# A change to a kernel

A Trainium2 kernel in raw Bass. Each change is traced through the code before it is run; then its result is given, and at the end why.

## The inputs

From the reference program:

~~~python
kernel_name = 'mk_decoder_postln_d1_seqx_r8_4dee4f'
~~~

The reference program's inputs, by name, type and shape:

~~~text
x: float32 [16, 56, 128]
ctx_768: float32 [16, 1500, 96]
L0_attn_in_proj_w: float32 [128, 288]
L0_attn_conv_w: float32 [4, 1, 288]
L0_attn_conv_b: float32 [288]
L0_attn_theta: float32 [1, 1, 32, 4, 4]
L0_attn_decay_slopes: float32 [28]
L0_attn_anchor_slopes: float32 [4]
L0_attn_score_scale: float32 [32]
L0_attn_deriv_logits: float32 [3]
L0_attn_norm_scale: float32 [32]
L0_attn_W_re: float32 [16, 4]
L0_attn_W_im: float32 [16, 4]
L0_attn_out_proj_w: float32 [128, 128]
L0_xattn_Wq: float32 [128, 128]
L0_xattn_bq: float32 [128]
L0_xattn_Wk: float32 [96, 128]
L0_xattn_bk: float32 [128]
L0_xattn_Wv: float32 [96, 128]
L0_xattn_bv: float32 [128]
L0_ffn_Wr: float32 [8, 128]
L0_ffn_br: float32 [8]
L0_ffn_W1: float32 [8, 512, 128]
L0_ffn_b1: float32 [8, 512]
L0_ffn_W2: float32 [8, 128, 512]
L0_ffn_b2: float32 [8, 128]
L0_ffn_gamma: float32 [128]
L0_ffn_beta: float32 [128]
~~~

## The kernel

This version passes the check below. Parts that the changes do not touch are left out, as marked.

~~~python
from contextlib import ExitStack
from math import log, pi, sqrt
import numpy as np
import concourse.bass as bass
from concourse import mybir
ALU = mybir.AluOpType
ACT = mybir.ActivationFunctionType
AX = mybir.AxisListType
F32 = mybir.dt.float32
F16 = mybir.dt.float16
U32 = mybir.dt.uint32
B, L, D = 16, 56, 128
K, H, M = 32, 4, 4
TAPS = 4
SK, DC = 1500, 96
E, F = 8, 512
T = B * L
HALVES = 2
HB = B // HALVES
HW = HB * L
PAIRS = B // 2
PT = 2 * L
PPH = PAIRS // HALVES
GAP = 64
GT = GAP + L
KP, KC = 125, 12
KR = 128
SN = 500
SB = SK // SN
# ... lines 30 to 32 left out
MAGIC = 1.5 * 2.0 ** 23
TURN = 6.283185
# ... lines 35 to 41 stand in the diff
    at, n = {}, 0
    for name, width in names:
        at[name] = (n, n + width)
        n += width
    return at, n
class Own:
    def __init__(self, eng, sem):
        self.eng, self.sem, self.base, self.n = eng, sem, 0, 0
    def turn(self, base):
        self.base, self.n = base, 0
    def mark(self, ins):
        ins.then_inc(self.sem, 1)
        self.n += 1
        return self.base + self.n
    def need(self, value):
        self.eng.wait_ge(self.sem, value)
def decoder_kernel(nc, x_T, x_tok, ctx, ctx_T, first, conv_w, small, w_1, w_2, out):
    with ExitStack() as stack:
        def sb(name, shape, dt=F32):
            return stack.enter_context(nc.sbuf_tensor(name, shape, dt))
        def sem(name):
            return stack.enter_context(nc.semaphore(name))
        bank = stack.enter_context(nc.psum_tensor("bank", [128, 8, 512], F32))
# ... lines 65 to 69 left out
        def par(name, rows=128):
            a, b = at1[name] if name in at1 else at2[name]
            return (first_sb if name in at1 else small_sb)[0:rows, a:b]
        ident = par("ident")
        w_conv = sb("w_conv", [128, 3, TAPS, D])
        w_blk = sb("w_blk", [128, 2 * M, D])
        w_rin = sb("w_rin", [128, 2 * M, H])
        time_w = sb("time_w", [128, L])
        reset = sb("reset", [128, M * HW])
        cst = sb("cst", [128, 4])
        sp = sb("sp", [128, 4])
# ... lines 81 to 91 stand in the diff
        turned_late = sb("turned_late", [128, 2 * T])
        x2T = turned_late[:, 0:T]
# ... lines 94 to 99 stand in the diff
        ph_0 = sb("ph_0", [128, M, HW])
        pc_0 = sb("pc_0", [128, M, HW])
        ph = [ph_0[:], turned_late[:, 0:M * HW].rearrange("p (m w) -> p m w", m=M)]
        pc = [pc_0[:], rows_late[:, 0:M * HW].rearrange("p (m w) -> p m w", m=M)]
        work = max((2 * M + 1) * HW, FC * PAIRS * HT)
        terms = sb("terms", [128, work])
        sums = sb("sums", [128, work])
        squares = sb("squares", [128, 2 * M * HW])
        y_gated = sb("y_gated", [128, HALVES, HW])
# ... lines 109 to 116 stand in the diff
        den = sb("den", [GT, 2])
        rden = sb("rden", [GT, 2])
        res = sb("res", [PT, D])
        x2_now = sb("x2_now", [PT, D])
        stat = sb("stat", [PT, PAIRS, 6])
# ... lines 122 to 128 stand in the diff
        w1l = sb("w1l", [128, 2, F], F16)
        w2h = sb("w2h", [128, 2, FC, D], F16)
        w2l = sb("w2l", [128, 2, FC, D], F16)
# ... lines 132 to 151 left out
        s_par = sem("small_params_loaded")
        s_xtok = sem("x_tokens_loaded")
        s_ctx = [sem(f"ctx_loaded_{s}") for s in range(2)]
        s_ctxT = [sem(f"ctxT_loaded_{s}") for s in range(2)]
# ... lines 156 to 160 left out
        s_xv = sem("values_read")
        s_sc = sem("scores_read")
        s_warm = sem("ones_for_warming")
# ... lines 164 to 166 left out
        s_sd = sem("small_dve")
        s_gate = sem("gate_read")
        s_phase = sem("phase_reduced")
# ... lines 170 to 173 left out
        s_re = sem("re_sums_done")
        s_ims = sem("im_sums_done")
        s_sq = sem("squares_done")
        s_blk = sem("group_weights_ready")
        s_y = sem("y_done")
        s_ss = sem("square_sums_done")
        s_v = sem("variance_ready")
        s_f = sem("factor_ready")
        s_yg = sem("y_gated_ready")
        s_o = sem("mix_out_done")
        s_var = sem("mix_variance_ready")
        s_rstd = sem("mix_rstd_ready")
        s_x1 = sem("x1_ready")
        s_x1t = sem("x1_turned")
# ... lines 188 to 195 stand in the diff
        a_res, a_rstd, a_x2 = sem("attended_stats_ready"), sem("attend_rstd_ready"), sem("x2_ready")
        a_x2t, a_x2T, a_x2s = sem("x2_turned"), sem("x2T_ready"), sem("x2_split")
# ... lines 198 to 212 left out
        s_store = sem("stored")
        block = stack.enter_context(nc.Block())
# ... lines 215 to 226 stand in the diff
            sp_.dma_start(first_sb[:], first).then_inc(s_in, 16)
            def taps(g):
                sp_.dma_start(convw_sb[:, g].rearrange("p k n -> p (k n)"),
                              conv_w[g * TAPS * D:(g + 1) * TAPS * D].partition_broadcast(128)).then_inc(s_cw[g], 16)
# ... lines 231 to 273 left out
            for half in range(HALVES):
# ... lines 275 to 278 left out
                sp_.dma_start(out[:, w, :], x1[:, w, :]).then_inc(s_store, 16)
            sp_.wait_ge(s_store, 16 * HALVES)
        @block.tensor
        def _(pe):
            def keep_warm(n, to=O_BANK[0]):
                for _ in range(n):
                    mm = pe.matmul(bank[:, to, 0:HW // 2], reset[:, 0:D], reset[:, 0:HW // 2], start=True,
# ... lines 286 to 292 stand in the diff
                pe.wait_ge(s_convw, (VALUE, SCORE, GATE).index(g) + 1)
                for k in range(TAPS):
                    mm = pe.matmul(bank[:, Z[c, g], 0:HW], w_conv[:, g, k, :],
                                   xpad[:, HB * c:HB * (c + 1), k:k + L], start=(k == 0), stop=(k == TAPS - 1))
# ... lines 297 to 304 stand in the diff
                    mm = pe.matmul(bank[:, Y_BANK[c], 0:HW], w_blk[:, j, :], sums[:, j * HW:(j + 1) * HW],
                                   start=(j == 0), stop=(j == 2 * M - 1))
                mm.then_inc(s_y, 1)
            def group_squares(c, first, last):
                for j in range(first, last):
# ... lines 310 to 316 stand in the diff
            def project_out(c):
                pe.wait_ge(s_yg, c + 1)
                for j in range(PPH):
# ... lines 320 to 428 stand in the diff
                    mm = pe.matmul(bank[:, n % 4, 0:HW], w[:, s, f * 128:(f + 1) * 128],
                                   x[:, c * HW:(c + 1) * HW], start=(k == 0), stop=(k == 2))
                mm.then_inc(m_l1, 1)
            def outs(e, s, n, last=False):
# ... lines 433 to 449 left out
                if last:
                    mm.then_inc(m_last, 1)
                elif n % 2:
                    mm.then_inc(m_l2, 1)
            def logits(i):
                return pe.matmul(bank[0:PT, 4, i * E:(i + 1) * E], x2T[:, i * PT:(i + 1) * PT], par("w_r"),
                                 start=True, stop=True)
            pe.wait_ge(m_wl, 1)
# ... lines 458 to 481 stand in the diff
                hidden(0, 0, n)
            pe.wait_ge(m_rw, 1)
            for i in range(PAIRS):
                mm = pe.transpose(bank[0:E, 4 + i // PPH, (i % PPH) * PT:(i % PPH + 1) * PT], rw[:, i, :],
                                  ident[0:PT, 0:PT])
            mm.then_inc(m_rt, 1)
            keep_warm(3, 7)
            for i in range(PAIRS):
                if i % PPH == 0:
                    pe.wait_ge(m_rwT, i // PPH + 1)
# ... lines 492 to 521 left out
        def _(act):
# ... lines 523 to 533 left out
            def read_values(c):
                act.wait_ge(s_z, Z[c, VALUE] + 1)
                nc.scalar.activation(xv[:, c, :], bank[:, Z[c, VALUE], 0:HW], ACT.Identity,
                                     bias=par("conv_b")[:, 0:1]).then_inc(s_xv, 1)
# ... lines 538 to 545 left out
            def read_gates(c):
                act.wait_ge(s_z, Z[c, GATE] + 1)
                gr = own.mark(nc.scalar.activation(xg[:, c, :], bank[:, Z[c, GATE], 0:HW], ACT.Identity,
                                                   bias=par("conv_b")[:, 1:2]))
                own.need(gr)
                nc.scalar.activation(gate[:, c, :], xg[:, c, :], ACT.Tanh, scale=0.5).then_inc(s_gate, 1)
            def angles(c):
                act.wait_ge(s_xv, c + 1)
                for k in range(2):
                    for m in (2 * k, 2 * k + 1):
                        ins = nc.scalar.activation(ph[c][:, m, :], xv[:, c, :], ACT.Identity, scale=theta_t[:, m:m + 1])
                    ins.then_inc(s_angle, 1)
            def cosines(c):
                for k in range(2):
                    m = slice(2 * k, 2 * k + 2)
                    act.wait_ge(s_phase, 2 * c + k + 1)
                    a = own.mark(nc.scalar.activation(pc[c][:, m, :], ph[c][:, m, :], ACT.Abs))
                    own.need(a)
                    nc.scalar.activation(pc[c][:, m, :], pc[c][:, m, :], ACT.Sin, scale=-TURN,
                                         bias=cst[:, C_HALFPI:C_HALFPI + 1]).then_inc(s_cos, 1)
            def sines(c):
                for k in range(2):
                    m = slice(2 * k, 2 * k + 2)
# ... lines 569 to 578 stand in the diff
                own.need(a)
                nc.scalar.activation(sc[:, c, :], sc[:, c, :], ACT.Exp, scale=-0.5,
                                     bias=cst[:, C_FACTOR:C_FACTOR + 1]).then_inc(s_f, 1)
            def inv_std(own_, var, tmp, to, done):
# ... lines 583 to 664 stand in the diff
                    act.wait_ge(m_b1, e + 1)
                act.wait_ge(m_l1, 8 * e + n + 1)
# ... lines 667 to 669 left out
            def relu_again(e, s, n, wait=True):
# ... lines 671 to 673 left out
                nc.scalar.activation(hid[:, n % 4, :], bank[:, n % 4, 0:HW], ACT.Relu, scale=1.0 / WS,
                                     bias=b1_now[:, s, f:f + 1]).then_inc(m_relu, 1)
# ... lines 676 to 735 left out
        def _(dve):
# ... lines 737 to 759 left out
            V.tensor_scalar(sp[:, 3:4], sp[:, 3:4], -1.0, None, ALU.mult).then_inc(s_sd, 1)
            V.tensor_tensor(sbias[:], par("conv_b")[:, 2:3], par("score_scale"), ALU.mult).then_inc(s_sd, 1)
# ... lines 762 to 768 left out
            fold(SCORE)
            fold(GATE)
# ... lines 771 to 786 stand in the diff
                V.tensor_scalar(sc[:, c, :], sc[:, c, :], 20.0, -20.0, ALU.min, ALU.max).then_inc(s_score, 1)
            def gates(c):
                dve.wait_ge(s_gate, c + 1)
                own.mark(V.scalar_tensor_tensor(gate[:, c, :], gate[:, c, :], 1.0, xg[:, c, :], ALU.add, ALU.mult))
# ... lines 791 to 813 left out
            def cos_terms(c, k):
                dve.wait_ge(s_cos, 2 * c + k + 1)
                dve.wait_ge(s_poly, c + 1)
                return own.mark(V.tensor_tensor(terms[:, k * W2:(k + 1) * W2].rearrange("p (m w) -> p m w", m=2),
                                                pc[c][:, 2 * k:2 * k + 2, :],
                                                poly[c].unsqueeze(1).broadcast_to([128, 2, HW]), ALU.mult))
            def sin_terms(c, k):
                dve.wait_ge(s_sin, 2 * c + k + 1)
                at = W + k * W2
                return own.mark(V.tensor_tensor(terms[:, at:at + W2].rearrange("p (m w) -> p m w", m=2),
                                                ph[c][:, 2 * k:2 * k + 2, :],
                                                poly[c].unsqueeze(1).broadcast_to([128, 2, HW]), ALU.mult))
# ... lines 826 to 847 stand in the diff
                                             ALU.max, ALU.mult))
                own.need(a)
                return own.mark(V.tensor_tensor(sc[:, c, :], sc[:, c, :], sc[:, c, :], ALU.mult))
            def split(which, e, s, turn, own_):
                raw = w_raw[:, s, which, :]
                high, low = ((w1h[:, s, :], w1l[:, s, :]),
                             (w2h[:, s].rearrange("p f d -> p (f d)"), w2l[:, s].rearrange("p f d -> p (f d)")))[which]
                dve.wait_ge(s_w[2 * which + s], turn)
                a = own_.mark(V.tensor_scalar(high, raw, WS, None, ALU.mult))
                own_.need(a)
                V.scalar_tensor_tensor(low, raw, WS, high, ALU.mult, ALU.subtract).then_inc(m_wl, 1)
            def variance(c):
                dve.wait_ge(s_ss, c + 1)
                own.need(dens[c])
                V.scalar_tensor_tensor(sc[:, c, :], bank[:, SS_BANK[c], 0:HW], 1.0 / (2 * H * M), sc[:, c, :],
                                       ALU.mult, ALU.add).then_inc(s_v, 1)
            def gated(c):
# ... lines 865 to 986 stand in the diff
                w = slice(c * PPH, (c + 1) * PPH)
                V.tensor_tensor(hl[:, s, f, w, 0:PT], hid[:, n % 4, :].rearrange("p (j t) -> p j t", j=PPH),
                                hh[:, s, f, w, 0:PT], ALU.subtract).then_inc(m_hl, 1)
            def add_outs(e, s, half):
                dve.wait_ge(m_l2, 2 * e + half + 3)
                dve.wait_ge(m_acc, 2 * e + half + 3)
                for j in range(PPH):
                    i = half * PPH + j
                    ins = V.scalar_tensor_tensor(acc[:, i, :], bank[0:PT, 4 + 2 * s + half, j * D:(j + 1) * D],
                                                 rws[:, i, bass.ds(e, 1)], acc[:, i, :], ALU.mult, ALU.add)
                ins.then_inc(m_acc, 1)
# ... lines 998 to 1004 stand in the diff
            weight_own = Own(dve, mo_v)
# ... lines 1006 to 1012 left out
            V.tensor_tensor(tsm[:, 0, :], top[:, :, 1], top[:, :, 0], ALU.subtract).then_inc(m_e, 1)
# ... lines 1014 to 1166 left out
def kernel(x, ctx_768, L0_attn_in_proj_w, L0_attn_conv_w, L0_attn_conv_b, L0_attn_theta, L0_attn_decay_slopes,
# ... lines 1168 to 1173 left out
    def f32(a):
        return np.asarray(a)
# ... lines 1176 to 1186 left out
    w_ri = np.concatenate([f32(L0_attn_W_re).reshape(H, M, H), f32(L0_attn_W_im).reshape(H, M, H)], axis=1)
    ns = f32(L0_attn_norm_scale).reshape(2, H, M).transpose(1, 0, 2).reshape(H, 2 * M)
    small = {
# ... lines 1190 to 1196 left out
        "norm_scale": np.tile(ns, (K, 1)),
        "w_ri": np.tile(w_ri.reshape(H, 2 * M * H), (K, 1)),
# ... lines 1199 to 1205 stand in the diff
        "w_r": f32(L0_ffn_Wr).T,
        "b_r": rows(L0_ffn_br),
# ... lines 1208 to 1233 left out
~~~

## The check

Each version is built for the chip and then run in the instruction-level simulator with its race detector on. The run must end, and the outputs must be finite and agree with the reference within bounds. A version can fail by a data race, a semaphore race, a deadlock, NaN or inf, wrong values, a read of memory that it has not written, or a refusal by the build. The simulator fills memory that was never written with NaN and refuses most reads of bytes that still belong to an earlier tile. The race detector takes semaphore waits and drains, with what follows from them, as order. Queue order serves between TensorE's matmuls and transposes, except in the row-tile case below; on another engine it does not order a compute instruction's write after an earlier compute instruction's read, whatever the distance. It also counts as data races, when nothing orders them, two engines on one PSUM bank and 32-partition quadrant, reads included; two matmuls from different row tiles of one tiling mode into one bank and quadrant; and two Pool instructions in which different Q7 cores both read or both write the same 16 partitions, the cores being counted from each operand's start partition. A wait on an engine's compute instruction covers its earlier compute instructions. Most reads of SBUF or PSUM bytes last written under another tensor's name are refused, padding included.

## Change 1, to the kernel above

~~~diff
--- before.py
+++ after.py
@@ -35,7 +35,7 @@
 LN_EPS = 1e-5
 V_DOWN = 20
 FIRST = [("w_in", 3 * D), ("conv_b", 3), ("theta", M), ("slope", 1), ("dist", L), ("score_scale", 1), ("deriv", 3)]
-SMALL = [("norm_scale", 2 * M), ("w_ri", 2 * M * H), ("group_mask", D), ("ident", D), ("w_out", D), ("w_q", D),
+SMALL = [("norm_scale", 2 * M), ("w_ri", 2 * M * H), ("group_mask", D), ("ident", D), ("w_out", D), ("w_qT", D),
          ("b_q", 1), ("w_k", DC + 1), ("w_v", D), ("w_r", E), ("b_r", E), ("gamma", D), ("beta", D), ("b_1", E * FC),
          ("b_2", D), ("iota", E)]
 def places(names):
@@ -81,11 +81,10 @@
         dsm = sb("dsm", [128, 12])
         theta_t = sb("theta_t", [128, M])
         sbias = sb("sbias", [128, 1])
-        qbias = sb("qbias", [128, 1])
+        qkbias = sb("qkbias", [DC + 1, 1])
         xpad = sb("xpad", [128, B, L + TAPS - 1])
         xtok = sb("xtok", [PT, PAIRS, D])
         x1 = sb("x1", [PT, PAIRS, D])
-        x1T = sb("x1T", [128, T])
         rows_late = sb("rows_late", [128, 2 * PAIRS * D])
         x2 = rows_late[0:PT, 0:PAIRS * D].rearrange("p (i d) -> p i d", i=PAIRS)
         x2b = rows_late[0:PT, PAIRS * D:].rearrange("p (i d) -> p i d", i=PAIRS)
@@ -94,6 +93,7 @@
         x2h = turned_late[:, T:T + T // 2].bitcast(F16)
         x2l = turned_late[:, T + T // 2:].bitcast(F16)
         xv = sb("xv", [128, HALVES, HW])
+        x1T = xv[:].rearrange("p c w -> p (c w)")
         xg = sb("xg", [128, HALVES, HW])
         sc = sb("sc", [128, HALVES, HW])
         gate = sb("gate", [128, HALVES, HW])
@@ -109,8 +109,8 @@
         poly = [sb("poly_0", [128, HW])[:], y_gated[:, 1, :]]
         ctx_slot = sb("ctx_slot", [KR, 2, 2, KC, DC])
         ctxT_slot = sb("ctxT_slot", [DC + 1, 2, 2, SK])
-        q_sb = sb("q_sb", [128, PT])
-        qk_sb = sb("qk_sb", [DC + 1, PT])
+        w_qk = sb("w_qk", [128, DC + 1])
+        qk_all = sb("qk_all", [DC + 1, T + GAP - L])
         neg_max = sb("neg_max", [128, 1])
         u_sb = sb("u_sb", [GT, DC + 1])
         uT_sb = sb("uT_sb", [DC + 1, PT])
@@ -122,7 +122,12 @@
         mv = sb("mv", [PT, PAIRS, 2])
         lnv = sb("lnv", [PT, PAIRS])
         rstd = sb("rstd", [PT, PAIRS])
+        attend_rstd = sb("attend_rstd", [PT, 1])
+        attend_lnv = sb("attend_lnv", [PT, 1])
+        attend_mv = sb("attend_mv", [PT, 2])
+        attend_stat = sb("attend_stat", [PT, 6])
         exp_sb = [squares[0:GT, s * SK:(s + 1) * SK] for s in range(2)]
+        squares_at = [squares[:], terms[:, 0:2 * M * HW]]
         expT_sb = ph_0[0:KP].rearrange("p m w -> p (m w)")[:, 0:KC * GT].rearrange("p (c q) -> p c q", c=KC)
         w_raw = sb("w_raw", [128, 2, 2, F])
         w1h = sb("w1h", [128, 2, F], F16)
@@ -188,8 +193,10 @@
         s_x1T = sem("x1T_ready")
         own_v, own_a = sem("vector_own"), sem("scalar_own")
         loop_v, loop_a, loop_g = sem("vector_attend_own"), sem("scalar_attend_own"), sem("gpsimd_attend_own")
-        a_q, a_qsb, a_qk, a_qksb = sem("q_done"), sem("q_read"), sem("qk_done"), sem("qk_read")
+        a_wqk, a_wqksb = sem("folded_query_weights_done"), sem("folded_query_weights_read")
+        a_qk, a_qksb = sem("qk_done"), sem("qk_read")
         a_s, a_max, a_exp, a_t = sem("scores_done"), sem("max_done"), sem("weights_done"), sem("weights_turned")
+        a_et0, s_yc = sem("first_turned_read"), sem("last_y_read")
         a_et, a_pv, a_u = sem("turned_read"), sem("context_sum_done"), sem("context_sum_read")
         a_ut, a_utsb, a_r = sem("context_sum_turned"), sem("context_sum_turned_read"), sem("values_done")
         a_vr, a_rden = sem("values_read_off_psum"), sem("inverse_sum_ready")
@@ -215,12 +222,16 @@
         VALUE, GATE, SCORE = range(3)
         Z_ORDER = [(0, VALUE), (0, SCORE), (1, VALUE), (1, SCORE), (0, GATE), (1, GATE)]
         Z = {cg: n for n, cg in enumerate(Z_ORDER)}
-        Y_BANK, SS_BANK, O_BANK, T_BANK = (6, 4), (7, 5), (3, 6), (6, 6)
+        Y_BANK, SS_BANK, O_BANK = (6, 7), (7, 7), (3, 7)
+        X1_PARTS = (range(0, 1), range(1, PPH), range(PPH, PAIRS))
+        T_BANK, QK_BANK = (4, 3, 7), (6, 5, 7)
+        SUM_BANK, TURN_BANK = 5, 6
         def part(e, n):
             return (n % FC, n // FC) if isinstance(e, int) and e in (0, E - 1) else (n // HALVES, n % HALVES)
         LAST_BANK = (6, 7, 0, 1)
         LAST_QUARTERS = tuple(range(2 * q, 2 * q + 2) for q in range(4))
         LAST_PARTS = (range(0, 2), range(2, PPH), range(PPH, PAIRS))
+        THIRD_BANK = [3 if i < PPH + 1 else 7 for i in range(PAIRS)]
         C_EPS, C_HALFPI, C_FACTOR, C_ONE = range(4)
         @block.sync
         def _(sp_):
@@ -286,7 +297,7 @@
                                    stop=True)
                 return mm
             pe.wait_ge(s_warm, 1)
-            keep_warm(4).then_inc(s_warm, 1)
+            keep_warm(7).then_inc(s_warm, 1)
             for c, g in Z_ORDER:
                 if g == VALUE:
                     pe.wait_ge(s_xT[c], 16)
@@ -297,8 +308,6 @@
                 mm.then_inc(s_z, 1)
             def group_sums(c, n):
                 pe.wait_ge(s_blk, 1)
-                if c and n == 0:
-                    pe.wait_ge(s_gate, 2)
                 for j in range(n * M, n * M + M):
                     if j % 2 == 0:
                         pe.wait_ge((s_re, s_ims)[n], 2 * c + (j % M) // 2 + 1)
@@ -310,7 +319,7 @@
                     if j % M == 0:
                         pe.wait_ge(s_sq, 2 * c + 1 + j // M)
                     mm = pe.matmul(bank[:, SS_BANK[c], 0:HW], par("group_mask"),
-                                   squares[:, j * HW:(j + 1) * HW],
+                                   squares_at[c][:, j * HW:(j + 1) * HW],
                                    start=(j == 0), stop=(j == 2 * M - 1))
                 if last == 2 * M:
                     mm.then_inc(s_ss, 1)
@@ -320,109 +329,113 @@
                     mm = pe.matmul(bank[0:PT, O_BANK[c], j * D:(j + 1) * D], y_gated[:, c, j * PT:(j + 1) * PT],
                                    par("w_out"), start=True, stop=True)
                 mm.then_inc(s_o, 1)
-            def turn_x1(c):
-                pe.wait_ge(s_x1, c + 1)
-                for j in range(PPH):
-                    mm = pe.transpose(bank[:, T_BANK[c], j * PT:(j + 1) * PT], x1[:, c * PPH + j, :],
-                                      ident[0:PT, 0:PT])
+            def turn_x1(n):
+                pe.wait_ge(s_x1, n + 1)
+                for j in X1_PARTS[n]:
+                    k = j - X1_PARTS[n][0]
+                    mm = pe.transpose(bank[:, T_BANK[n], k * PT:(k + 1) * PT], x1[:, j, :], ident[0:PT, 0:PT])
                 mm.then_inc(s_x1t, 1)
-            pe.wait_ge(s_phase, 1)
-            keep_warm(8, to=SS_BANK[0])
-            group_sums(0, 0)
-            group_sums(0, 1)
-            group_squares(0, 0, 2 * M)
-            group_sums(1, 0)
-            project_out(0)
-            group_sums(1, 1)
-            def query(i):
-                pe.matmul(bank[:, 7, 0:PT], par("w_q"), x1T[:, bass.ds(i * PT, PT)],
-                          start=True, stop=True).then_inc(a_q, 1)
-            def query_keys(i):
-                pe.wait_ge(a_qsb, i + 1)
-                pe.matmul(bank[0:DC + 1, 7, 128:128 + PT], par("w_k"), q_sb[:], start=True, stop=True).then_inc(a_qk, 1)
-            def scores(i, s, turn):
-                pe.wait_ge(a_qksb, i + 1)
-                pe.wait_ge(s_ctxT[s], turn)
+            def query_keys(n):
+                pe.wait_ge(s_x1T, n + 1)
+                a, b = X1_PARTS[n][0] * PT, (X1_PARTS[n][-1] + 1) * PT
+                pe.matmul(bank[0:DC + 1, QK_BANK[n], 0:b - a], w_qk[:], x1T[:, a:b], start=True,
+                          stop=True).then_inc(a_qk, 1)
+            def scores(i):
+                s = i % 2
+                pe.wait_ge(a_qksb, 1 if i == 0 else 2 if i < PPH else 3)
+                pe.wait_ge(s_ctxT[s], 32 * (i // 2 + 1))
                 for n in range(SB):
                     for j, rows in ((0, GAP), (1, L)):
-                        mm = pe.matmul(bank[j * GAP:j * GAP + rows, n, 0:SN], qk_sb[:, j * L:j * L + rows],
+                        at = i * PT + j * L
+                        mm = pe.matmul(bank[j * GAP:j * GAP + rows, n, 0:SN], qk_all[:, at:at + rows],
                                        ctxT_slot[:, s, j, n * SN:(n + 1) * SN], start=True, stop=True)
                 mm.then_inc(a_s, 1)
-            def turn_weights(s, third):
+            def turn_weights(i, third):
+                if third == 2 and THIRD_BANK[i] == 3:
+                    pe.wait_ge(a_et0, i + 1)
+                to = (3, 4, THIRD_BANK[i])[third]
                 for c in range(4 * third, 4 * third + 4):
-                    mm = pe.transpose(bank[0:KP, 3 + third, (c % 4) * GT:(c % 4 + 1) * GT],
-                                      exp_sb[s][:, c * KP:(c + 1) * KP], ident[0:GT, 0:GT])
+                    mm = pe.transpose(bank[0:KP, to, (c % 4) * GT:(c % 4 + 1) * GT],
+                                      exp_sb[i % 2][:, c * KP:(c + 1) * KP], ident[0:GT, 0:GT])
                 mm.then_inc(a_t, 1)
-            def context_sum(i, s, turn):
-                pe.wait_ge(a_et, 3 * i + 3)
-                pe.wait_ge(s_ctx[s], turn)
+            def context_sum(i):
+                s = i % 2
+                if i:
+                    pe.wait_ge(a_vr, i)
+                pe.wait_ge(a_et0, i + 1)
+                pe.wait_ge(a_et, 2 * i + 2)
+                pe.wait_ge(s_ctx[s], 32 * (i // 2 + 1))
                 for c in range(KC):
                     for j, rows in ((0, GAP), (1, L)):
-                        mm = pe.matmul(bank[j * GAP:j * GAP + rows, 6, 0:DC],
+                        mm = pe.matmul(bank[j * GAP:j * GAP + rows, SUM_BANK, 0:DC],
                                        expT_sb[:, c, j * GAP:j * GAP + rows], ctx_slot[0:KP, s, j, c, :],
                                        start=(c == 0), stop=(c == KC - 1))
                 mm.then_inc(a_pv, 1)
             def turn_sum(i):
+                if i:
+                    pe.wait_ge(a_x2T, i)
                 pe.wait_ge(a_u, i + 1)
-                pe.transpose(bank[0:DC + 1, 7, 256:256 + GT], u_sb[:], ident[0:GT, 0:GT]).then_inc(a_ut, 1)
+                pe.transpose(bank[0:DC + 1, TURN_BANK, 256:256 + GT], u_sb[:], ident[0:GT, 0:GT]).then_inc(a_ut, 1)
             def values(i):
                 pe.wait_ge(a_utsb, i + 1)
-                pe.matmul(bank[0:PT, 6, 128:128 + D], uT_sb[:], par("w_v", DC + 1), start=True,
+                pe.matmul(bank[0:PT, SUM_BANK, 128:128 + D], uT_sb[:], par("w_v", DC + 1), start=True,
                           stop=True).then_inc(a_r, 1)
             def turn_x2(i):
                 pe.wait_ge(a_x2, i + 1)
-                pe.transpose(bank[:, 7, 384:384 + PT], x2_now[:], ident[0:PT, 0:PT]).then_inc(a_x2t, 1)
-            def attend_turn(i, s, ctxT_next, ctx_last, stage=2, more=True, last=False):
-                if stage:
-                    if stage == 1:
-                        turn_x1(1)
-                        pe.wait_ge(s_x1T, 2)
-                    if stage == 2:
-                        pe.wait_ge(a_vr, i - 1)
-                    context_sum(i - 1, 1 - s, ctx_last)
+                pe.transpose(bank[:, TURN_BANK, 384:384 + PT], x2_now[:], ident[0:PT, 0:PT]).then_inc(a_x2t, 1)
+            def attend_turn(i):
                 pe.wait_ge(a_exp, i + 1)
-                if not last:
-                    scores(i + 1, 1 - s, ctxT_next)
-                if more:
-                    if stage == 2:
-                        pe.wait_ge(a_x2T, i - 1)
-                    query(i + 2)
-                if more:
-                    query_keys(i + 2)
-                turn_weights(s, 0)
-                turn_weights(s, 1)
-                if stage:
-                    if more:
-                        pe.wait_ge(a_qksb, i + 3)
+                if i + 1 < PAIRS:
+                    scores(i + 1)
+                if i == 1:
+                    pe.wait_ge(s_yc, 1)
+                    group_squares(1, 0, 2 * M)
+                if i:
+                    context_sum(i - 1)
+                if i == 2:
+                    turn_x1(2)
+                turn_weights(i, 0)
+                turn_weights(i, 1)
+                if i == 2:
+                    query_keys(2)
+                if i:
                     turn_sum(i - 1)
-                turn_weights(s, 2)
-                if stage:
+                turn_weights(i, 2)
+                if i == 0:
+                    group_sums(1, 1)
+                if i:
                     values(i - 1)
-                if stage == 2:
+                if i >= 2:
                     turn_x2(i - 2)
-            group_squares(1, 0, 2)
+                if i == 1:
+                    project_out(1)
+            pe.wait_ge(s_par, 16)
+            pe.matmul(bank[:, 7, 0:DC + 1], par("w_qT"), par("w_k"), start=True, stop=True)
+            pe.matmul(bank[0:DC + 1, 7, 128:129], par("w_k"), par("b_q"), start=True, stop=True).then_inc(a_wqk, 1)
+            pe.wait_ge(s_xv, 1)
+            keep_warm(10, 0)
+            group_sums(0, 0)
+            pe.wait_ge(a_wqksb, 2)
+            group_squares(0, 0, M)
+            keep_warm(4, 0)
+            group_sums(0, 1)
+            keep_warm(3, 0)
+            group_squares(0, M, 2 * M)
+            keep_warm(7, 0)
+            pe.wait_ge(s_sc, 2)
+            project_out(0)
+            keep_warm(6, 0)
+            pe.wait_ge(s_gate, 2)
             turn_x1(0)
-            group_squares(1, 2, 4)
-            pe.wait_ge(s_x1T, 1)
-            query(0)
-            group_squares(1, 4, 6)
             query_keys(0)
-            group_squares(1, 6, 2 * M)
             pe.wait_ge(s_ones, 1)
-            scores(0, 0, 32)
-            query(1)
-            project_out(1)
+            scores(0)
+            turn_x1(1)
             query_keys(1)
-            pe.wait_ge(a_qksb, 2)
-            keep_warm(3)
-            attend_turn(0, 0, 32, None, stage=0)
-            pe.wait_ge(a_qksb, 3)
-            attend_turn(1, 1, 64, 32, stage=1)
-            with pe.Fori(1, PAIRS // 2 - 1) as t:
-                attend_turn(2 * t, 0, 32 * t + 32, 32 * t)
-                attend_turn(2 * t + 1, 1, 32 * t + 64, 32 * t + 32)
-            attend_turn(PAIRS - 2, 0, 16 * PAIRS, 16 * PAIRS - 32, more=False)
-            attend_turn(PAIRS - 1, 1, None, 16 * PAIRS, more=False, last=True)
+            pe.wait_ge(s_v, 1)
+            group_sums(1, 0)
+            for i in range(PAIRS):
+                attend_turn(i)
             def hidden(e, s, n):
                 f, c = part(e, n)
                 for k, (w, x) in enumerate(((w1h, x2h), (w1h, x2l), (w1l, x2h))):
@@ -458,24 +471,23 @@
             pe.wait_ge(a_x2s, PAIRS)
             hidden(0, 0, 0)
             hidden(0, 0, 1)
-            pe.wait_ge(a_vr, PAIRS - 1)
-            context_sum(PAIRS - 1, 1, 16 * PAIRS)
+            context_sum(PAIRS - 1)
             pe.wait_ge(a_x2T, PAIRS - 1)
             turn_x2(PAIRS - 2)
             hidden(0, 0, 2)
-            keep_warm(2, 5)
+            keep_warm(2, 7)
             pe.wait_ge(a_x2T, PAIRS)
             turn_sum(PAIRS - 1)
             hidden(0, 0, 3)
             values(PAIRS - 1)
             for i in range(PAIRS - 1):
                 logits(i)
-            keep_warm(2, 5)
+            keep_warm(2, 7)
             turn_x2(PAIRS - 1)
-            keep_warm(1, 5)
+            keep_warm(1, 7)
             pe.wait_ge(a_x2T, PAIRS + 1)
             logits(PAIRS - 1).then_inc(m_log, 1)
-            keep_warm(2, 5)
+            keep_warm(2, 7)
             pe.wait_ge(a_x2s, 2 * PAIRS)
             for n in range(4, 8):
                 pe.wait_ge(m_relu, n - 3)
@@ -569,10 +581,11 @@
                     nc.scalar.activation(ph[c][:, m, :], ph[c][:, m, :], ACT.Sin, scale=TURN).then_inc(s_sin, 1)
             def square(c, n):
                 act.wait_ge((s_re, s_ims)[n], 2 * c + 2)
-                if c:
-                    act.wait_ge(s_ss, c)
                 w = slice(n * M * HW, (n + 1) * M * HW)
-                nc.scalar.activation(squares[:, w], sums[:, w], ACT.Square).then_inc(s_sq, 1)
+                nc.scalar.activation(squares_at[c][:, w], sums[:, w], ACT.Square).then_inc(s_sq, 1)
+            def last_y():
+                act.wait_ge(s_y, 4)
+                nc.scalar.copy(y_gated[:, 1, :], bank[:, Y_BANK[1], 0:HW]).then_inc(s_yc, 1)
             def factor(c):
                 act.wait_ge(s_v, c + 1)
                 a = own.mark(nc.scalar.activation(sc[:, c, :], sc[:, c, :], ACT.Ln, scale=2.0 ** -V_DOWN))
@@ -583,82 +596,91 @@
                 a = own_.mark(nc.scalar.activation(tmp, var, ACT.Ln, bias=cst[0:PT, C_EPS:C_EPS + 1]))
                 own_.need(a)
                 nc.scalar.activation(to, tmp, ACT.Exp, scale=-0.5).then_inc(done, 1)
-            def mix_inv_std(c):
-                w = slice(c * PPH, (c + 1) * PPH)
-                act.wait_ge(s_var, c + 1)
+            def mix_inv_std(n):
+                w = slice(X1_PARTS[n][0], X1_PARTS[n][-1] + 1)
+                act.wait_ge(s_var, n + 1)
                 inv_std(own, mv[:, w, 1], lnv[:, w], rstd[:, w], s_rstd)
-            def x1T_copy(c):
-                act.wait_ge(s_x1t, c + 1)
-                nc.scalar.copy(x1T[:, c * HW:(c + 1) * HW], bank[:, T_BANK[c], 0:HW]).then_inc(s_x1T, 1)
+            def x1T_copy(n):
+                act.wait_ge(s_x1t, n + 1)
+                a, b = X1_PARTS[n][0] * PT, (X1_PARTS[n][-1] + 1) * PT
+                nc.scalar.copy(x1T[:, a:b], bank[:, T_BANK[n], 0:b - a]).then_inc(s_x1T, 1)
+            def folded_query_weights():
+                act.wait_ge(a_wqk, 1)
+                nc.scalar.copy(w_qk[:], bank[:, 7, 0:DC + 1]).then_inc(a_wqksb, 1)
+                nc.scalar.activation(qkbias[:], bank[0:DC + 1, 7, 128:129], ACT.Copy, scale=1.0 / sqrt(D)
+                                     ).then_inc(a_wqksb, 1)
+            def queried_keys(n):
+                act.wait_ge(a_qk, n + 1)
+                a, b = X1_PARTS[n][0] * PT, (X1_PARTS[n][-1] + 1) * PT
+                nc.scalar.activation(qk_all[:, a:b], bank[0:DC + 1, QK_BANK[n], 0:b - a], ACT.Identity,
+                                     bias=qkbias[:], scale=1.0 / sqrt(D)).then_inc(a_qksb, 1)
+            loop = Own(act, loop_a)
+            def weights_exp(i):
+                s = i % 2
+                act.wait_ge(a_max, i + 1)
+                nc.scalar.activation(exp_sb[s].rearrange("q (n k) -> q n k", n=SB), bank[0:GT, 0:SB, 0:SN], ACT.Exp,
+                                     bias=neg_max[0:GT, :], accum_out=den[:, s:s + 1]).then_inc(a_exp, 1)
+            def turned_copy(i):
+                act.wait_ge(a_t, 3 * i + 1)
+                nc.scalar.copy(expT_sb[:, 0:4, :], bank[0:KP, 3, 0:4 * GT].rearrange("p (c q) -> p c q", c=4)
+                               ).then_inc(a_et0, 1)
+            def turned_sum(i):
+                act.wait_ge(a_ut, i + 1)
+                nc.scalar.copy(uT_sb[:].rearrange("d (j l) -> d j l", j=2),
+                               bank[0:DC + 1, TURN_BANK, 256:256 + 2 * GAP]
+                               .rearrange("d (j l) -> d j l", j=2)[:, :, 0:L]).then_inc(a_utsb, 1)
+            def attended_inv_std(i):
+                act.wait_ge(a_res, i + 1)
+                inv_std(loop, attend_mv[:, 1:2], attend_lnv[:], attend_rstd[:], a_rstd)
+            def attend_turn(i):
+                if i == 2:
+                    mix_inv_std(2)
+                if i + 1 < PAIRS:
+                    weights_exp(i + 1)
+                if i == 1:
+                    factor(1)
+                if i == 2:
+                    x1T_copy(2)
+                turned_copy(i)
+                if i == 0:
+                    square(1, 1)
+                    last_y()
+                if i == 2:
+                    queried_keys(2)
+                if i:
+                    turned_sum(i - 1)
+                    attended_inv_std(i - 1)
             read_values(0)
             angles(0)
             read_scores(0)
-            read_values(1)
             exponentials(0)
-            angles(1)
             act.preload_act_table_set("trig_and_small")
             cosines(0)
             sines(0)
+            read_values(1)
+            angles(1)
             read_scores(1)
+            folded_query_weights()
             cosines(1)
             sines(1)
+            square(0, 0)
             act.preload_act_table_set("exp_and_others")
             exponentials(1)
-            square(0, 0)
+            read_gates(0)
             square(0, 1)
-            read_gates(0)
             read_gates(1)
             act.preload_act_table_set("natural_log_exp_and_others")
             factor(0)
+            mix_inv_std(0)
+            mix_inv_std(1)
+            x1T_copy(0)
+            queried_keys(0)
+            x1T_copy(1)
+            queried_keys(1)
             square(1, 0)
-            square(1, 1)
-            mix_inv_std(0)
-            x1T_copy(0)
-            loop = Own(act, loop_a)
-            def queries(i):
-                act.wait_ge(a_q, i + 1)
-                nc.scalar.activation(q_sb[:], bank[:, 7, 0:PT], ACT.Identity, bias=qbias[:],
-                                     scale=1.0 / sqrt(D)).then_inc(a_qsb, 1)
-            def weights_exp(i, s):
-                act.wait_ge(a_max, i + 1)
-                nc.scalar.activation(exp_sb[s].rearrange("q (n k) -> q n k", n=SB), bank[0:GT, 0:SB, 0:SN], ACT.Exp,
-                                     bias=neg_max[0:GT, :], accum_out=den[:, s:s + 1]).then_inc(a_exp, 1)
-            def turned_sum(i):
-                act.wait_ge(a_ut, i + 1)
-                nc.scalar.copy(uT_sb[:].rearrange("d (j l) -> d j l", j=2),
-                               bank[0:DC + 1, 7, 256:256 + 2 * GAP].rearrange("d (j l) -> d j l", j=2)[:, :, 0:L]
-                               ).then_inc(a_utsb, 1)
-            def attended_inv_std(i):
-                act.wait_ge(a_res, i + 1)
-                inv_std(loop, mv[:, 0, 1:2], lnv[:, 0:1], rstd[:, 0:1], a_rstd)
-            def attend_turn(i, s, first=False, second=False, more=True, last=False):
-                if second:
-                    x1T_copy(1)
-                if more:
-                    queries(i + 2)
-                if not last:
-                    weights_exp(i + 1, 1 - s)
-                act.wait_ge(a_t, 3 * i + 1)
-                nc.scalar.copy(expT_sb[:, 0:4, :], bank[0:KP, 3, 0:4 * GT].rearrange("p (c q) -> p c q", c=4)
-                               ).then_inc(a_et, 1)
-                if not first:
-                    turned_sum(i - 1)
-                    attended_inv_std(i - 1)
-            act.wait_ge(s_sd, 4)
-            queries(0)
-            factor(1)
-            queries(1)
-            weights_exp(0, 0)
-            mix_inv_std(1)
-            attend_turn(0, 0, first=True)
-            attend_turn(1, 1, second=True)
-            with act.Fori(1, PAIRS // 2 - 1) as t:
-                loop.turn(2 * t - 1)
-                attend_turn(2 * t, 0)
-                attend_turn(2 * t + 1, 1)
-            loop.turn(PAIRS - 3)
-            attend_turn(PAIRS - 2, 0, more=False)
-            attend_turn(PAIRS - 1, 1, more=False, last=True)
+            weights_exp(0)
+            for i in range(PAIRS):
+                attend_turn(i)
             def relu(e, s, n):
                 f, c = part(e, n)
                 if n == 0:
@@ -771,16 +793,18 @@
             own.need(1)
             dve.wait_ge(s_warm, 2)
             own.mark(V.memset(reset[:].rearrange("p (n l) -> p n l", l=L)[:, :, 0:1], 0.0))
-            dve.wait_ge(s_par, 16)
-            V.tensor_scalar(qbias[:], par("b_q"), 1.0 / sqrt(D), None, ALU.mult).then_inc(s_sd, 1)
-            a = own.mark(V.tensor_tensor(w_rin[:], par("w_ri").rearrange("p (j h) -> p j h", j=2 * M),
-                                         par("norm_scale").unsqueeze(2).broadcast_to([128, 2 * M, H]), ALU.mult))
-            own.need(a)
-            for j in range(2 * M):
-                ins = V.tensor_tensor(w_blk[:, j, :].rearrange("p (k h) -> p k h", k=K),
-                                      w_rin[:, j, :].unsqueeze(1).broadcast_to([128, K, H]),
-                                      par("group_mask").rearrange("p (k h) -> p k h", k=K), ALU.mult)
-            ins.then_inc(s_blk, 1)
+            def group_weights(first, last):
+                if first == 0:
+                    dve.wait_ge(s_par, 16)
+                    a = own.mark(V.tensor_tensor(w_rin[:], par("w_ri").rearrange("p (j h) -> p j h", j=2 * M),
+                                                 par("norm_scale").unsqueeze(2).broadcast_to([128, 2 * M, H]), ALU.mult))
+                    own.need(a)
+                for j in range(first, last):
+                    ins = V.tensor_tensor(w_blk[:, j, :].rearrange("p (k h) -> p k h", k=K),
+                                          w_rin[:, j, :].unsqueeze(1).broadcast_to([128, K, H]),
+                                          par("group_mask").rearrange("p (k h) -> p k h", k=K), ALU.mult)
+                if last == 2 * M:
+                    ins.then_inc(s_blk, 1)
             W = M * HW
             def clip(c):
                 dve.wait_ge(s_sc, c + 1)
@@ -826,22 +850,21 @@
             def scan(at, k):
                 w = slice(at + k * W2, at + (k + 1) * W2)
                 return V.tensor_tensor_scan(sums[:, w], reset[:, 0:W2], terms[:, w], 0.0, ALU.mult, ALU.add)
-            def scan_re(c, terms_ready):
-                for k in range(2):
-                    own.need(terms_ready[k])
-                    if c and k == 0:
-                        dve.wait_ge(s_y, 2 * c - 1)
-                        dve.wait_ge(s_sq, 2 * c - 1)
-                    scan(0, k).then_inc(s_re, 1)
+            def scan_re(c, k):
+                own.need(terms_ready[c][k])
+                if c and k == 0:
+                    dve.wait_ge(s_y, 1)
+                    dve.wait_ge(s_sq, 1)
+                scan(0, k).then_inc(s_re, 1)
+            def scan_weights():
                 return own.mark(V.tensor_tensor_scan(sums[:, 2 * W:2 * W + HW], reset[:, 0:HW],
                                                      terms[:, 2 * W:2 * W + HW], 0.0, ALU.mult, ALU.add))
-            def scan_im(c, sines_ready, ks=(0, 1)):
-                for k in ks:
-                    own.need(sines_ready[k])
-                    if c and k == 0:
-                        dve.wait_ge(s_y, 2 * c)
-                        dve.wait_ge(s_sq, 2 * c)
-                    scan(W, k).then_inc(s_ims, 1)
+            def scan_im(c, k):
+                own.need(sines_ready[c][k])
+                if c and k == 0:
+                    dve.wait_ge(s_y, 2)
+                    dve.wait_ge(s_sq, 2)
+                scan(W, k).then_inc(s_ims, 1)
             def denominator(c, weights_summed):
                 own.need(weights_summed)
                 a = own.mark(V.tensor_scalar(sc[:, c, :], sums[:, 2 * W:2 * W + HW], 1e-4, sqrt(LN_EPS),
@@ -865,122 +888,129 @@
                 dve.wait_ge(s_f, c + 1)
                 a = own.mark(V.tensor_tensor(gate[:, c, :], gate[:, c, :], sc[:, c, :], ALU.mult))
                 own.need(a)
-                V.tensor_tensor(y_gated[:, c, :], bank[:, Y_BANK[c], 0:HW], gate[:, c, :], ALU.mult).then_inc(s_yg, 1)
+                if c:
+                    dve.wait_ge(s_yc, 1)
+                V.tensor_tensor(y_gated[:, c, :], y_gated[:, 1, :] if c else bank[:, Y_BANK[0], 0:HW], gate[:, c, :],
+                                ALU.mult).then_inc(s_yg, 1)
             def mixed(c):
                 w = slice(c * PPH, (c + 1) * PPH)
                 dve.wait_ge(s_o, c + 1)
                 a = own.mark(V.tensor_tensor(x1[:, w, :], bank[0:PT, O_BANK[c], 0:PPH * D]
                                              .rearrange("p (j d) -> p j d", j=PPH), xtok[:, w, :], ALU.add))
                 own.need(a)
-                for j in range(c * PPH, (c + 1) * PPH):
-                    a = own.mark(V.bn_stats(stat[:, j, :], x1[:, j, :]))
-                own.need(a)
-                for j in range(c * PPH, (c + 1) * PPH):
-                    ins = V.bn_aggr(mv[:, j, :], stat[:, j, :])
-                ins.then_inc(s_var, 1)
-            def mixed_norm(c):
-                dve.wait_ge(s_rstd, c + 1)
-                for j in range(c * PPH, (c + 1) * PPH):
+                for n in (2,) if c else (0, 1):
+                    for j in X1_PARTS[n]:
+                        a = own.mark(V.bn_stats(stat[:, j, :], x1[:, j, :]))
+                    own.need(a)
+                    for j in X1_PARTS[n]:
+                        ins = V.bn_aggr(mv[:, j, :], stat[:, j, :])
+                    ins.then_inc(s_var, 1)
+            def mixed_norm(n):
+                dve.wait_ge(s_rstd, n + 1)
+                for j in X1_PARTS[n]:
                     ins = V.tensor_scalar(x1[:, j, :], x1[:, j, :], mv[:, j, 0:1], rstd[:, j:j + 1],
                                           ALU.subtract, ALU.mult)
                 ins.then_inc(s_x1, 1)
+            terms_ready, sines_ready = ([None, None], [None, None]), ([None, None], [None, None])
             phases(0, 0, between=lambda: clip(0))
             phases(0, 1)
             weights(0)
-            terms_ready = [cos_terms(0, 0)]
+            group_weights(0, 4)
+            terms_ready[0][0] = cos_terms(0, 0)
+            group_weights(4, 2 * M)
+            terms_ready[0][1] = cos_terms(0, 1)
+            sines_ready[0][:] = sin_terms(0, 0), sin_terms(0, 1)
             phases(1, 0)
             phases(1, 1)
-            terms_ready.append(cos_terms(0, 1))
-            sines_ready = [sin_terms(0, 0), sin_terms(0, 1)]
-            b = scan_re(0, terms_ready)
+            scan_re(0, 0)
+            scan_re(0, 1)
+            dens = [scan_weights()]
             clip(1)
-            scan_im(0, sines_ready)
-            dens = [denominator(0, b)]
+            scan_im(0, 0)
+            scan_im(0, 1)
+            dens[0] = denominator(0, dens[0])
+            gates(0)
             weights(1)
-            terms_ready = [cos_terms(1, 0), cos_terms(1, 1)]
-            sines_ready = [sin_terms(1, 0), sin_terms(1, 1)]
-            gates(0)
-            b = scan_re(1, terms_ready)
             variance(0)
-            scan_im(1, sines_ready, [0])
+            terms_ready[1][0] = cos_terms(1, 0)
             gated(0)
-            scan_im(1, sines_ready, [1])
+            terms_ready[1][1] = cos_terms(1, 1)
             dve.wait_ge(s_xtok, 16)
             mixed(0)
-            dens.append(denominator(1, b))
+            sines_ready[1][0] = sin_terms(1, 0)
             mixed_norm(0)
+            mixed_norm(1)
             gates(1)
-            split(0, 0, 0, 16, own)
+            sines_ready[1][1] = sin_terms(1, 1)
+            scan_re(1, 0)
+            scan_re(1, 1)
+            dens.append(scan_weights())
             V.memset(carrier[:], 0.0).then_inc(a_x2T, 1)
             loop = Own(dve, loop_v)
-            def query_keys(i):
-                dve.wait_ge(a_qk, i + 1)
-                V.tensor_copy(qk_sb[:], bank[0:DC + 1, 7, 128:128 + PT]).then_inc(a_qksb, 1)
             def maximum(i):
                 dve.wait_ge(a_s, i + 1)
                 V.tensor_reduce(neg_max[0:GT, :], bank[0:GT, 0:SB, 0:SN], AX.XY, ALU.max,
                                 negate=True).then_inc(a_max, 1)
             def x2T_copy(i):
                 dve.wait_ge(a_x2t, i + 1)
-                V.tensor_copy(x2T[:, bass.ds(i * PT, PT)], bank[:, 7, 384:384 + PT]).then_inc(a_x2T, 1)
-            def inverse(i, s):
+                V.tensor_copy(x2T[:, i * PT:(i + 1) * PT], bank[:, TURN_BANK, 384:384 + PT]).then_inc(a_x2T, 1)
+            def inverse(i):
+                s = i % 2
                 dve.wait_ge(a_exp, i + 1)
                 V.reciprocal(rden[:, s:s + 1], den[:, s:s + 1]).then_inc(a_rden, 1)
-            def sum_copy(i, s):
+            def sum_copy(i):
+                s = i % 2
                 dve.wait_ge(a_rden, i + 1)
                 dve.wait_ge(a_pv, i + 1)
-                V.tensor_scalar(u_sb[:, 0:DC], bank[0:GT, 6, 0:DC], rden[:, s:s + 1], None, ALU.mult).then_inc(a_u, 1)
+                V.tensor_scalar(u_sb[:, 0:DC], bank[0:GT, SUM_BANK, 0:DC], rden[:, s:s + 1], None,
+                                ALU.mult).then_inc(a_u, 1)
             def turned_copy(i):
                 for n in (1, 2):
                     dve.wait_ge(a_t, 3 * i + n + 1)
-                    V.tensor_copy(expT_sb[:, 4 * n:4 * n + 4, :], bank[0:KP, 3 + n, 0:4 * GT]
+                    V.tensor_copy(expT_sb[:, 4 * n:4 * n + 4, :], bank[0:KP, 4 if n == 1 else THIRD_BANK[i], 0:4 * GT]
                                   .rearrange("p (c q) -> p c q", c=4)).then_inc(a_et, 1)
-            def attended(i, check=True):
+            def attended(i):
                 dve.wait_ge(a_r, i + 1)
-                V.tensor_tensor(res[:], bank[0:PT, 6, 128:128 + D],
-                                x1[:, bass.ds(i, 1), :].rearrange("p i d -> p (i d)"), ALU.add).then_inc(a_vr, 1)
+                V.tensor_tensor(res[:], bank[0:PT, SUM_BANK, 128:128 + D], x1[:, i, :], ALU.add).then_inc(a_vr, 1)
                 dve.wait_ge(a_vr, i + 1)
-                a = loop.mark(V.bn_stats(stat[:, 0, :], res[:]))
+                a = loop.mark(V.bn_stats(attend_stat[:], res[:]))
                 loop.need(a)
                 V.tensor_copy(carrier[:, 0:1], cst[:, 0:1])
-                V.bn_aggr(mv[:, 0, :], stat[:, 0, :]).then_inc(a_res, 1)
+                V.bn_aggr(attend_mv[:], attend_stat[:]).then_inc(a_res, 1)
+                if 4 <= i < 7:
+                    split((0, 1, 0)[i - 4], (0, 0, 1)[i - 4], (0, 0, 1)[i - 4], 16, own)
                 dve.wait_ge(a_rstd, i + 1)
-                if check:
+                if i:
                     dve.wait_ge(a_x2t, i)
                     dve.wait_ge(a_x2s, 2 * i - 1)
-                V.tensor_scalar(x2_now[:], res[:], mv[:, 0, 0:1], rstd[:, 0:1], ALU.subtract,
+                V.tensor_scalar(x2_now[:], res[:], attend_mv[:, 0:1], attend_rstd[:], ALU.subtract,
                                 ALU.mult).then_inc(a_x2, 1)
-            def attend_turn(i, s, stage=2, more=True, last=False):
-                if not last:
+            def attend_turn(i):
+                if i == 2:
+                    mixed(1)
+                if i + 1 < PAIRS:
                     maximum(i + 1)
-                inverse(i, s)
-                if stage:
-                    sum_copy(i - 1, 1 - s)
-                if more:
-                    query_keys(i + 2)
+                if i == 0:
+                    scan_im(1, 0)
+                    scan_im(1, 1)
+                    dens[1] = denominator(1, dens[1])
+                if i == 1:
+                    variance(1)
+                if i == 2:
+                    mixed_norm(2)
+                inverse(i)
+                if i:
+                    sum_copy(i - 1)
+                if i == 1:
+                    gated(1)
                 turned_copy(i)
-                if stage == 2:
+                if i >= 2:
                     x2T_copy(i - 2)
-                if stage:
-                    attended(i - 1, stage == 2)
-            query_keys(0)
-            variance(1)
-            split(1, 0, 0, 16, own)
-            gated(1)
+                if i:
+                    attended(i - 1)
             maximum(0)
-            query_keys(1)
-            mixed(1)
-            mixed_norm(1)
-            attend_turn(0, 0, stage=0)
-            split(0, 1, 1, 16, own)
-            attend_turn(1, 1, stage=1)
-            with dve.Fori(1, PAIRS // 2 - 1) as t:
-                loop.turn(2 * t - 1)
-                attend_turn(2 * t, 0)
-                attend_turn(2 * t + 1, 1)
-            loop.turn(PAIRS - 3)
-            attend_turn(PAIRS - 2, 0, more=False)
-            attend_turn(PAIRS - 1, 1, more=False, last=True)
+            for i in range(PAIRS):
+                attend_turn(i)
             def hidden_low(e, s, n):
                 f, c = part(e, n)
                 dve.wait_ge(m_relu, 8 * e + n + 1)
@@ -998,7 +1028,7 @@
             hidden_low(0, 0, 0)
             hidden_low(0, 0, 1)
             x2T_copy(PAIRS - 2)
-            sum_copy(PAIRS - 1, 1)
+            sum_copy(PAIRS - 1)
             attended(PAIRS - 1)
             x2T_copy(PAIRS - 1)
             hidden_low(0, 0, 2)
@@ -1199,7 +1229,7 @@
         "group_mask": (group[:, None] == group[None]).astype(np.float32),
         "ident": np.eye(128, dtype=np.float32),
         "w_out": f32(L0_attn_out_proj_w),
-        "w_q": f32(L0_xattn_Wq),
+        "w_qT": f32(L0_xattn_Wq).T,
         "b_q": f32(L0_xattn_bq)[:, None],
         "w_k": np.concatenate([f32(L0_xattn_Wk), f32(L0_xattn_bk)[None]]).T,
         "w_v": pad(np.concatenate([f32(L0_xattn_Wv), f32(L0_xattn_bv)[None]])),
~~~

### Trace

1. Hunks in order.
- SMALL and inputs: `w_q` becomes `w_qT`, same width.
- Buffers: `qbias` becomes `qkbias` [97,1]. `x1T` becomes a view of `xv`. `q_sb`/`qk_sb` give way to `w_qk` and `qk_all` [97, 904]. `attend_*` statistics are new. `squares_at[1]` lies in `terms[:, 0:3584]`.
- Semaphores: `a_q`, `a_qsb` go. `a_wqk`, `a_wqksb`, `a_et0`, `s_yc` come. `a_et` drops to two per pair.
- Banks: Y (6,7), SS (7,7), O (3,7), T (4,3,7), QK (6,5,7), SUM 5, TURN 6, THIRD 3 or 7.
- TensorE: first warming is 7 long; the `s_phase` wait and the wait on `s_gate` in `group_sums` go; folded query weights; the loop is unrolled; tail warming moves to bank 7.
- ScalarE: squares go to `squares_at`, `last_y`, new order, queried keys in three parts.
- VectorE: `qbias` goes, `group_weights` is split and moved, scans are split, `gated(1)` reads `y_gated`, the loop is unrolled.

2. Folded weights. `w_qT` [128,128] as stationary and `w_k` [128,97] give Wq·Wk at bank 7, columns 0:97; `w_k` against `b_q` gives 97 rows at column 128. Scale 1/sqrt(D) is applied once to each in `queried_keys` and `qkbias`. Both groups start with `start=True` and neither accumulates, so cleared bits cost nothing. `pe.wait_ge(s_par, 16)` covers the operands. Values and shapes agree.

3. Is bank 7 free for `group_squares(0, 0, M)`? `pe.wait_ge(a_wqksb, 2)` follows both ScalarE reads. `group_sums(1, 0)` into bank 7 comes after `pe.wait_ge(s_v, 1)`, the read by `variance(0)`. In turn 1 `s_yc` 1 stands before `group_squares(1, ...)`, and `project_out(1)` follows `s_yg` 2, hence `variance(1)`. These uses are in order.

4. Early banks. Z banks are 0,1,2,3,4,5 for V0,S0,V1,S1,G0,G1. Bank 3 for `project_out(0)` has `s_sc` 2. Bank 4 for `turn_x1(0)` and bank 5 for `query_keys(1)` have `s_gate` 2. Bank 6 for `query_keys(0)` follows `s_x1` 1, hence `gated(0)`. `turn_x1(1)` into bank 3 waits `s_x1` 2, after `mixed(0)` read it. Each is ordered.

5. The warming matmuls also read SBUF: `reset[:, 0:D]` and `reset[:, 0:HW // 2]`, columns 0 to 223. VectorE writes in these columns of `reset` twice: the first fill releases `s_warm`, and later `dve.wait_ge(s_warm, 2)` is followed by `V.memset(reset[...][:, :, 0:1], 0.0)`, touching columns 0, 56, 112, 168 and on to 1736. The wait `s_warm` 2 orders the first seven warming matmuls before that write. What orders later warming matmuls after it?

6. Before the change: `pe.wait_ge(s_phase, 1)` stood before `keep_warm(8, to=SS_BANK[0])`. `s_phase` comes from the phase reduction, in `phases(0, 0, ...)`, which VectorE issues after the memset; a wait on an engine's compute instruction covers its earlier compute instructions. That wait has been removed.

7. After the change, every TensorE wait before `keep_warm(10, 0)` is:
- `s_warm` 1, the first fill.
- `s_xT[c]` 16, loads.
- `s_convw` 1, 2, 3. The body of `fold` is left out, but `fold(SCORE)` and `fold(GATE)` are called just above `own.need(1)`, the `s_warm` wait and the memset. A count raised by those folds covers VectorE only up to the fold of the gate.
- `s_par` 16, a load.
- `s_xv` 1, from ScalarE's `read_values(0)`, which waits `s_z` 1, a TensorE count.

8. Could `s_xv` 1 bring the memset through ScalarE? `read_values(0)` is the first printed call there; before it only setup lines are left out, and its printed wait is `s_z`. ScalarE's later waits on `s_phase` come in `cosines(0)`, after `s_xv` 1 was raised. The 4th `s_sd` increment, which used to follow the memset, is gone, and its wait stood much later. No printed edge runs from the memset to `keep_warm(10, 0)`.

9. The pair is therefore VectorE writing `reset` columns 0, 56, 112, 168 and TensorE reading them, the two engines tied only by `s_warm` 2 in the other direction. The Trainium skill's architecture overview says that engines run in parallel and synchronise only through semaphores. The next ordering wait is `s_blk` in `group_sums(0, 0)`, after the ten matmuls. The product goes to scratch bank 0 and is never used, so values do not suffer, but the access is unordered.

10. Shared SBUF. `x1T` over `xv`: `x1T_copy(0)` waits `s_x1t` 1, from `s_x1` 1, which VectorE raises after `weights(1)` and the phases; earlier ScalarE angles feed those phases. `squares_at[1]`: `square(1, 0)` waits `s_re` 4, after the scans of terms 0:W; `square(1, 1)` waits `s_ims` 4. The weight column block 2W: is outside it. `last_y` writes `y_gated[:, 1, :]`, which is `poly[1]`, after `s_y` 4, hence after `s_ims` 4 and all readers of `poly[1]`. No conflict in these.

11. Query keys. `scores(i)` reads `qk_all` from 112i to 112i+64 and from 112i+56 to 112i+112; the last is 896, all written. The pad columns 896 to 903 are never read. `a_qksb` 1, 2, 3 are raised by three calls, and pair 4 waits 3. This holds.

12. Attend banks. Pair 0: ScalarE reads bank 3, `a_et0` 1 gates the third group there. Pair 4 is the same. Pair 5 moves to bank 7, whose last reader `queried_keys(2)` is covered by `a_qksb` 3. `context_sum(i-1)` waits `a_et0` i and `a_et` 2i, so banks 3, 4 and 7 are read before they are rewritten. Bank 5 is guarded by `a_vr`, `a_u`; bank 6 by `a_x2T` and `a_utsb`. In the tail `a_et` 16 frees bank 7 for warming.

13. Deadlock check. Turn 1: TensorE `scores(2)`, squares, then VectorE `maximum(2)`, `variance(1)`, ScalarE `weights_exp(2)`, `factor(1)`, VectorE `gated(1)`, TensorE `project_out(1)` last. Turn 2: `mixed(1)`, `mix_inv_std(2)`, `mixed_norm(2)`, `turn_x1(2)`, `x1T_copy(2)`, `query_keys(2)`, `queried_keys(2)`. Neither has a cycle. Whether unprinted queues use the old `a_et` count cannot be seen.

14. Weighing: the only fault found is the unordered `reset` access at the moved warming, present in every schedule for a detector that counts waits. It is met early, before any attend work. The forecast is a data race between VectorE's memset of `reset` and TensorE's `keep_warm(10, 0)`; the remaining doubt is in the left-out setup lines.

Verdict before the run: it fails with a data race (chance of passing: 11 in 100).

### Result

The version failed with a data race.

~~~text
RaceCondition: Single-core race (core 0)
READ(reset) without proper synchronization with prior op WRITE(reset) which is DVE instruction #22, but this READ is only synchronized with DVE instructions through #21.
Prior Instruction I-1940 : DVE Memset wait:S[ones_for_warming]>=2 out=[dt.float32@reset_set:[[1792, 128], [56, 32]]] mode=Const constant=0  update:S[vector_own]++1
Current Instruction I-248 :  PE Matmult wait:S[values_read]>=1 out=[dt.float32@bank_set:[[4096, 128], [1, 224]]] in=[dt.float32@reset_set:[[1792, 128], [1, 224]], dt.float32@reset_set:[[1792, 128], [1, 128]]] start_tensor_calc=True stop_tensor_calc=True tile_size=(128, 128) tile_position=(0, 0) 
~~~

## Trying a fix

Step 9 already found this: the message's DVE instruction #22 is the `V.memset` on `reset`, and the Matmult with `values_read` >= 1 is in `keep_warm(10, 0)`. A repair needs a VectorE count raised after that memset; the removed `s_phase` 1 likely supplies it, beside `s_xv` for bank 0.

~~~diff
--- before.py
+++ after.py
@@ -414,4 +414,5 @@
             pe.matmul(bank[0:DC + 1, 7, 128:129], par("w_k"), par("b_q"), start=True, stop=True).then_inc(a_wqk, 1)
             pe.wait_ge(s_xv, 1)
+            pe.wait_ge(s_phase, 1)
             keep_warm(10, 0)
             group_sums(0, 0)
~~~

`phases(0, 0)` follows the memset on VectorE, so `s_phase` 1 covers it for this and every later warming. The reduction needs no TensorE result issued after the new wait, so no cycle arises; no count changes. The remaining risk is a second fault hidden until now, in the reordered attend turns or in left-out queues that count `a_et` or alias `terms`. The printed orders there hold, so a pass is likelier. Chance of passing: 80 in 100.

The patched version passed the check.

The run confirms that `s_phase` 1 covers the memset and that no second fault was hidden; the patched version was not run on a chip. The patch cures the race with more order than needed: the warming also waits for the phase reduction, though by the rule a wait on the memset's own `vector_own` count should do; that was not run. That the reduction needs no later TensorE result was a guess at the left-out body of `phases`.

## Why change 1 failed

The deciding rule is the check's own: only waits and drains, with what follows from them, order two different engines here, and an order in one direction gives none in the other. The Trainium skill's architecture overview likewise has engines synchronise only through semaphores. Before the change, `pe.wait_ge(s_phase, 1)` protected the warming reads.

On a chip the missing order is real but harmless to results: the product lands in bank 0, already read (`s_xv` 1) and later overwritten by `scores(0)` with `start=True`, and a read does not disturb the memset. The code supports this; not run.

The trace in hindsight. The forecast of the trace was right, and steps 5 to 9 decided it. The result settles the doubt of steps 7, 8 and 14 about the left-out `fold` body and setup lines: what TensorE had waited for reaches only DVE #21. Step 6 relied on the left-out body of `phases` for where `s_phase` is raised; the pass of the patched version bears it out. Step 13 left other queues' use of `a_et` unseen; the patched version passed with the same counts, so no deadlock came from them.

To carry over. When a wait before an instruction is removed or replaced, list every write to the operands that the instruction reads, second partial writes included, and find what still orders each one before the read; an unused product does not exempt the read.
